# A change to a kernel

A Trainium2 kernel in raw Bass. Each change is traced through the code before it is run; then its result is given, and at the end why.

## The inputs

From the reference program:

~~~python
kernel_name = 'mk_adj_resnorm_d4_adj_r2_e7fe7d'
~~~

The reference program's inputs, by name, type and shape:

~~~text
x: float32 [2048, 256]
adj: float32 [2048, 2048]
L0_gnn_W_sa: float32 [256, 256]
L0_gnn_a_sa: float32 [1, 512]
L0_gnn_W_gcnb: float32 [256, 256]
L0_gnn_b_gcnb: float32 [256]
L0_gnn_Wa: float32 [1, 512]
L0_gnn_ba: float32 [1]
L0_gnn_Wb: float32 [1, 512]
L0_gnn_bb: float32 [1]
L1_gnn_W: float32 [8, 256, 32]
L1_gnn_b: float32 [8, 32]
L2_gnn_W: float32 [256, 256]
L2_gnn_b: float32 [256]
L3_gnn_W: float32 [256, 256]
L3_gnn_b: float32 [256]
~~~

## The kernel

This version passes the check below.

~~~python
from contextlib import ExitStack
import concourse.bass as bass
from concourse import mybir
F32 = mybir.dt.float32
F16 = mybir.dt.float16
ALU = mybir.AluOpType
ACT = mybir.ActivationFunctionType
P = 128
CI = 512
LN_EPS = 1e-5
DEN_EPS = 1e-5
DEG_EPS = 1e-8
SLOPE = 0.01
def build(nc, x, adj, W_sa, a_sa, W_gcnb, b_gcnb, Wa, ba, Wb, bb, W1, b1, W2, b2, W3, b3, out):
    N, D = x.shape
    T = N // P
    K = D // P
    C = N // CI
    TC = CI // P
    Q = T // TC
    HEADS, _, DPH = W1.shape
    LAYERS = 3
    STEPS = LAYERS * C
    HI, LO = 0, 1
    U, ONE, V = D, D + 2, D + 2
    GW = D + 4
    with ExitStack() as ctx:
        def sb(name, shape, dt=F32):
            return ctx.enter_context(nc.sbuf_tensor(name, shape, dt))
        def sem(name):
            return ctx.enter_context(nc.semaphore(name))
        adjT = sb("adjT", [P, C, T, CI], F16)
        rows = sb("rows", [P, TC * N])
        adj_in = rows[:, :].rearrange("p (s n) -> p s n", s=TC)
        xs = rows[:, :].bitcast(F16).rearrange("p (l h t d) -> p l h t d", l=2, h=2, t=T)
        x_in = sb("x_in", [P, TC, D])
        y = x_in
        xT = sb("xT", [P, K, TC, P])
        x32 = sb("x32", [P, T, D])
        h1 = sb("h1", [P, T, D + 2])
        gs = sb("gs", [P, 2, T, GW], F16)
        sl = sb("sl", [P, 2, N])
        YT = sl[:, 0, 0:K * CI].rearrange("p (k n) -> p k n", k=K)
        lr = sb("lr", [P, TC, CI])
        er = sb("er", [P, TC, CI])
        w_raw = lr[:, 0:2, :].rearrange("p l (k n) -> p l k n", k=K)
        a_bc = er[:, 0, :]
        products = er[:, 1:3, :].rearrange("p a (k d) -> p (a k) d", d=D)
        wH = sb("wH", [P, K, D + 1])
        wG = sb("wG", [P, K, GW])
        wL = sb("wL", [P, LAYERS, K, D])
        wl = sb("wl", [P, K])
        wl_rep = sb("wl_rep", [P, K, P])
        bias = sb("bias", [P, 1 + LAYERS, D])
        bab = sb("bab", [P, 2])
        ident = sb("ident", [P, P])
        srs = sb("srs", [P, 2, T])
        vab = sb("vab", [P, T, 2])
        scale = sb("scale", [P, LAYERS, T])
        bscale = sb("bscale", [P, LAYERS, T])
        btmp = sb("btmp", [P, D])
        ab = sb("ab", [P, TC, 2])
        rd = sb("rd", [P, TC])
        v = sb("v", [P, TC, D])
        st = sb("st", [P, TC, 6])
        mv = sb("mv", [P, TC, 2])
        rs = sb("rs", [P, TC])
        half = sb("half", [P, D])
        minus_half = sb("minus_half", [P, T])
        ps = ctx.enter_context(nc.psum_tensor("ps", [P, 8, CI], F32))
        H_BANK, G_BANK, X_BANK, S_BANK = 4, 5, 6, 7
        XA = TC
        Z_BANK = 4
        x_loaded = [sem(f"x_loaded{i}") for i in range(TC)]
        adj_loaded = [sem(f"adj_loaded{i}") for i in range(TC)]
        early_weights = sem("early_weights")
        late_weights = sem("late_weights")
        ident_ready = sem("ident_ready")
        tables_ready = sem("tables_ready")
        folded = sem("folded")
        w_transposed = sem("w_transposed")
        w_copied = sem("w_copied")
        x_transposed = sem("x_transposed")
        xT_copied = sem("xT_copied")
        x_kept = sem("x_kept")
        adj_transposed = sem("adj_transposed")
        act_copied = sem("act_copied")
        dve_copied = sem("dve_copied")
        hg_done = sem("hg_done")
        hg_copied = sem("hg_copied")
        g_split = sem("g_split")
        sl_done = sem("sl_done")
        sl_copied = sem("sl_copied")
        xb_done = sem("xb_done")
        xb_read = sem("xb_read")
        lr_ready = sem("lr_ready")
        exp_done = sem("exp_done")
        e_ready = sem("e_ready")
        e_used = sem("e_used")
        ab_ready = sem("ab_ready")
        ab_tanh = sem("ab_tanh")
        sum_ready = sem("sum_ready")
        sum_tanh = sem("sum_tanh")
        xn_ready = sem("xn_ready")
        hi_ready = sem("hi_ready")
        split_ready = sem("split_ready")
        var_ready = sem("var_ready")
        rs_ready = sem("rs_ready")
        dis_ready = sem("dis_ready")
        bias_temp = sem("bias_temp")
        bias_added = sem("bias_added")
        yt_done = sem("yt_done")
        yt_copied = sem("yt_copied")
        z_done = sem("z_done")
        dve_done = sem("dve_done")
        stored = sem("stored")
        x_t = x.rearrange("(t p) d -> t p d", p=P)
        adj_t = adj.rearrange("(t p) n -> t p n", p=P)
        out_c = out.rearrange("(c t p) d -> c p t d", p=P, t=TC)
        EARLY, LATE = 3 + 4 + 3, 2 + K + 3
        def split_step(s, layers=LAYERS):
            layer = s // C
            if not isinstance(layer, int):
                layer = layer.with_bounds(min_val=0, max_val=layers - 1)
            return layer, s % C
        def row(v1):
            return v1.rearrange("(a n) -> a n", a=1)
        block = ctx.enter_context(nc.Block())
        @block.sync
        def _(sp):
            def load(c, it):
                sp.dma_start(x_in[:, it, :], x_t[c * TC + it]).then_inc(x_loaded[it], 16)
            def load_adj(c, it):
                sp.dma_start(adj_in[:, it, :], adj_t[c * TC + it]).then_inc(adj_loaded[it], 16)
            for it in range(TC):
                load(0, it)
                load_adj(0, it)
            with sp.Fori(1, C) as c:
                for it in range(TC):
                    t = c * TC + it
                    sp.wait_ge(x_transposed, t - TC + 1)
                    sp.wait_ge(x_kept, t - TC + 1)
                    load(c, it)
                    sp.wait_ge(adj_transposed, Q * (t - TC + 1))
                    load_adj(c, it)
            for c in range(C):
                sp.wait_ge(xn_ready, LAYERS * T + (c + 1) * TC)
                sp.dma_start(out_c[c], x32[:, c * TC:(c + 1) * TC, :]).then_inc(stored, 16)
            sp.wait_ge(stored, 16 * C)
        @block.gpsimd
        def _(pool):
            for l, w in ((1, W2), (2, W3)):
                pool.dma_start(w_raw[:, l - 1], w.rearrange("(k p) i -> p k i", p=P)).then_inc(late_weights, 16)
            for k in range(K):
                pool.dma_start(wL[:, 0, k, :].rearrange("p (h e) -> p h e", h=HEADS),
                               W1[:, k * P:(k + 1) * P, :].rearrange("h p e -> p h e")).then_inc(late_weights, 16)
            for n, b in enumerate((b1.rearrange("h e -> (h e)"), b2, b3)):
                pool.dma_start(bias[:, n + 1, :], row(b).broadcast_to([P, D])).then_inc(late_weights, 16)
            nc.gpsimd.memset(ident[:, :], 0.0).then_inc(ident_ready, 1)
            pool.wait_ge(ident_ready, 1)
            nc.gpsimd.affine_select(out=ident[:, :], in_=ident[:, :], compare_op=ALU.not_equal, fill=1.0,
                                    base=0, pattern=[[-1, P]], channel_multiplier=1).then_inc(ident_ready, 1)
            nc.gpsimd.memset(h1[:, :, D:D + 1], 1.0)
            nc.gpsimd.memset(gs[:, HI, :, ONE:ONE + 1], 1.0)
            nc.gpsimd.memset(gs[:, HI, :, ONE + 1:GW], 0.0)
            nc.gpsimd.memset(gs[:, LO, :, ONE:GW], 0.0)
            nc.gpsimd.memset(half[:, :], 0.5)
            nc.gpsimd.memset(minus_half[:, :], -0.5)
            nc.gpsimd.memset(scale[:, 0:2, :], 1.0)
            nc.gpsimd.memset(bscale[:, 0:1, :], 1.0)
            nc.gpsimd.memset(bscale[:, 2:3, :], 1.0).then_inc(tables_ready, 1)
            pool.wait_ge(tables_ready, 1)
            with pool.Fori(0, C) as c:
                for it in range(TC):
                    pool.wait_ge(x_loaded[it], 16 * (c + 1))
                    nc.gpsimd.tensor_tensor(x32[:, bass.ds(c * TC + it, 1), :], x_in[:, it:it + 1, :],
                                            half[:, :].rearrange("p (o d) -> p o d", o=1), ALU.add).then_inc(x_kept, 1)
            pool.wait_ge(late_weights, 16 * LATE)
            pool.sem_inc(bias_added, 1)
            def inverse_root(count, a, b):
                pool.wait_ge(var_ready, count)
                nc.gpsimd.tensor_tensor(rs[:, a:b], rs[:, a:b], minus_half[:, a:b], ALU.pow).then_inc(rs_ready, 1)
            def add_bias(n, l, t):
                pool.wait_ge(split_ready, n + 1)
                pool.wait_ge(bias_added, n + 1)
                nc.gpsimd.tensor_tensor(btmp[:, :], bias[:, bass.ds(l + 1, 1), :],
                                        bscale[:, bass.ds(l, 1), bass.ds(t, 1)].broadcast_to([P, 1, D]),
                                        ALU.mult).then_inc(bias_temp, 1)
                pool.wait_ge(bias_temp, n + 1)
                nc.gpsimd.tensor_tensor(x32[:, bass.ds(t, 1), :], x32[:, bass.ds(t, 1), :], btmp[:, :],
                                        ALU.add).then_inc(bias_added, 1)
            with pool.Fori(0, C) as c:
                inverse_root(c + 1, 0, TC)
                for it in range(TC):
                    add_bias(c * TC + it, 0, c * TC + it)
            nc.gpsimd.tensor_tensor(scale[:, 2, :], scale[:, 2, :], minus_half[:, :], ALU.pow
                                    ).then_inc(dis_ready, 1)
            with pool.Fori(0, STEPS - C) as s:
                l, c = split_step(s, LAYERS - 1)
                for pair in range(TC // 2):
                    inverse_root(C + 2 * s + pair + 1, 2 * pair, 2 * pair + 2)
                    for it in (2 * pair, 2 * pair + 1):
                        add_bias(T + s * TC + it, l + 1, c * TC + it)
            with pool.Fori(STEPS - C, STEPS) as s:
                for pair in range(TC // 2):
                    inverse_root(C + 2 * s + pair + 1, 2 * pair, 2 * pair + 2)
        @block.scalar
        def _(act):
            act.dma_start(wH[:, :, 0:D], W_sa.rearrange("(k p) e -> p k e", p=P)).then_inc(early_weights, 16)
            act.dma_start(a_bc, a_sa.broadcast_to([P, 2 * D])).then_inc(early_weights, 16)
            act.dma_start(wG[:, :, 0:D], W_gcnb.rearrange("(k p) e -> p k e", p=P)).then_inc(early_weights, 16)
            for n, w in enumerate((Wa, Wb)):
                for half in range(2):
                    act.dma_start(wG[:, :, D + 2 * half + n],
                                  w[0, half * D:(half + 1) * D].rearrange("(k p) -> p k", p=P),
                                  allow_slow_non_contiguous=True).then_inc(early_weights, 16)
            for n, b in enumerate((ba, bb)):
                act.dma_start(bab[:, n:n + 1], row(b).broadcast_to([P, 1])).then_inc(early_weights, 16)
            act.dma_start(bias[:, 0, :], row(b_gcnb).broadcast_to([P, D])).then_inc(early_weights, 16)
            act.sem_inc(xT_copied, 1)
            act.sem_inc(act_copied, 2)
            act.sem_inc(hg_copied, 1)
            act.sem_inc(sl_copied, 1)
            for l in range(1, LAYERS):
                act.wait_ge(w_transposed, l)
                nc.scalar.activation(wL[:, l, :, :].rearrange("p k n -> p (k n)"), ps[:, l - 1, :],
                                     ACT.Copy).then_inc(w_copied, 1)
            with act.Fori(0, C) as c:
                for it in range(TC):
                    t = c * TC + it
                    act.wait_ge(x_transposed, t + 1)
                    nc.scalar.activation(xT[:, :, it, :], ps[:, X_BANK, 0:D].rearrange("p (k n) -> p k n", k=K),
                                         ACT.Copy).then_inc(xT_copied, 1)
                    for q in range(2):
                        act.wait_ge(adj_transposed, Q * t + q + 1)
                        nc.scalar.activation(adjT[:, bass.ds(c, 1), TC * q:TC * (q + 1), it * P:(it + 1) * P],
                                             ps[:, q, :].rearrange("p (r n) -> p r n", r=TC),
                                             ACT.Copy).then_inc(act_copied, 1)
                    act.wait_ge(hg_done, 2 * t + 1)
                    nc.scalar.activation(h1[:, bass.ds(t, 1), 0:D], ps[:, H_BANK, 0:D], ACT.Copy)
                    act.wait_ge(hg_done, 2 * t + 2)
                    nc.scalar.activation(gs[:, HI, bass.ds(t, 1), 0:U + 2], ps[:, G_BANK, 0:U + 2],
                                         ACT.Copy).then_inc(hg_copied, 1)
                act.wait_ge(sl_done, c + 1)
                nc.scalar.activation(sl[:, 0, bass.ds(c * CI, CI)], ps[:, S_BANK, :], ACT.Copy)
                nc.scalar.activation(sl[:, 1, bass.ds(c * CI, CI)], ps[:, S_BANK, :], ACT.Copy,
                                     scale=SLOPE).then_inc(sl_copied, 1)
            with act.Fori(0, C) as c:
                for jt in range(T):
                    act.wait_ge(lr_ready, c * T + jt + 1)
                    nc.scalar.activation(lr[:, jt % TC, :], lr[:, jt % TC, :], ACT.Exp,
                                         bias=srs[:, 1, jt:jt + 1], scale=-1.0).then_inc(exp_done, 1)
                    if jt == TC:
                        act.wait_ge(ab_ready, c + 1)
                        nc.scalar.activation(ab[:, :, :], ab[:, :, :], ACT.Tanh, scale=0.5).then_inc(ab_tanh, 1)
                for it in range(TC):
                    act.wait_ge(sum_ready, c * TC + it + 2)
                    nc.scalar.activation(y[:, it, :], y[:, it, :], ACT.Tanh, scale=0.5).then_inc(sum_tanh, 1)
                for it in range(TC):
                    t = c * TC + it
                    act.wait_ge(xn_ready, t + 1)
                    nc.scalar.activation(xs[:, 0, HI, bass.ds(t, 1), :], x32[:, bass.ds(t, 1), :],
                                         ACT.Copy).then_inc(hi_ready, 1)
            def evacuate(s):
                for k in range(K):
                    act.wait_ge(yt_done, K * s + k + 1)
                    nc.scalar.activation(YT[:, k, :], ps[:, bass.ds((s % 2) * K + k, 1), :],
                                         ACT.Copy).then_inc(yt_copied, 1)
            def split_hi(s):
                l, c = split_step(s, LAYERS - 1)
                for it in range(TC):
                    act.wait_ge(xn_ready, T + s * TC + it + 1)
                    nc.scalar.activation(xs[:, bass.ds((l + 1) % 2, 1), HI,
                                            bass.ds(c * TC + it, 1), :],
                                         x32[:, bass.ds(c * TC + it, 1), :], ACT.Copy,
                                         scale=scale[:, bass.ds(l + 1, 1), bass.ds(c * TC + it, 1)]
                                         ).then_inc(hi_ready, 1)
            evacuate(0)
            act.wait_ge(dis_ready, 1)
            with act.Fori(1, STEPS - C + 1) as s:
                split_hi(s - 1)
                evacuate(s)
            with act.Fori(STEPS - C + 1, STEPS) as s:
                evacuate(s)
        @block.vector
        def _(dve):
            done = [0]
            class Chain:
                def __init__(self, turn=0, per=0):
                    self.base, self.per, self.k, self.turn = done[0], per, 0, turn
                def __call__(self, ins):
                    self.k += 1
                    ins.then_inc(dve_done, 1)
                def wait(self):
                    dve.wait_ge(dve_done, self.turn * self.per + (self.base + self.k))
                def end(self, turns=1):
                    assert turns == 1 or self.k == self.per, self.k
                    done[0] = self.base + self.k * turns
            dve.sem_inc(dve_copied, 2)
            dve.sem_inc(e_ready, TC)
            dve.sem_inc(g_split, 1)
            dve.sem_inc(xb_read, 1)
            dve.sem_inc(sum_ready, 1)
            dve.wait_ge(early_weights, 16 * EARLY)
            chain = Chain()
            for k in range(K):
                nc.vector.tensor_tensor_reduce(products[:, 2 * k, :], wH[:, k, 0:D], a_bc[:, D:2 * D], 1.0, 0.0, ALU.mult, ALU.add,
                                               wH[:, k, D:D + 1])
                chain(nc.vector.tensor_tensor_reduce(products[:, 2 * k + 1, :], wH[:, k, 0:D], a_bc[:, 0:D], 1.0, 0.0, ALU.mult,
                                                     ALU.add, wl[:, k:k + 1]))
            dve.wait_ge(ident_ready, 2)
            chain.wait()
            for k in range(K):
                nc.vector.tensor_scalar(wl_rep[:, k, :], ident[:, :], 0.0, wl[:, k:k + 1], ALU.mult,
                                        ALU.add).then_inc(folded, 1)
            chain.end()
            with dve.Fori(0, C) as c:
                for it in range(TC):
                    t = c * TC + it
                    for q in range(2, 4):
                        dve.wait_ge(adj_transposed, Q * t + q + 1)
                        nc.vector.tensor_copy(adjT[:, bass.ds(c, 1), TC * q:TC * (q + 1), it * P:(it + 1) * P],
                                              ps[:, q, :].rearrange("p (r n) -> p r n", r=TC)
                                              ).then_inc(dve_copied, 1)
                    dve.wait_ge(hg_copied, t + 2)
                    nc.vector.tensor_scalar(srs[:, 0, bass.ds(t, 1)], ps[:, H_BANK, D:D + 1], 1.0 - SLOPE, None,
                                            ALU.mult)
                    nc.vector.tensor_scalar(srs[:, 1, bass.ds(t, 1)], ps[:, H_BANK, D:D + 1], -SLOPE, None,
                                            ALU.mult)
                    nc.vector.tensor_tensor(vab[:, bass.ds(t, 1), :], ps[:, G_BANK, V:V + 2], bab[:, :], ALU.add)
                    nc.vector.tensor_tensor(gs[:, LO, bass.ds(t, 1), 0:U + 2], ps[:, G_BANK, 0:U + 2],
                                            gs[:, HI, bass.ds(t, 1), 0:U + 2], ALU.subtract).then_inc(g_split, 1)
            dve.wait_ge(sl_copied, C + 1)
            dve.wait_ge(tables_ready, 1)
            dve.wait_ge(late_weights, 16 * LATE)
            dve.wait_ge(w_copied, LAYERS - 1)
            dve.wait_ge(g_split, T + 1)
            dve.wait_ge(x_kept, T)
            with dve.Fori(0, C) as c:
                chain = Chain(c, 8)
                def leaky(jt):
                    dve.wait_ge(e_ready, c * T + jt + 1)
                    nc.vector.scalar_tensor_tensor(
                        out=lr[:, jt % TC, :], in0=sl[:, 0, bass.ds(c * CI, CI)], scalar=srs[:, 0, jt:jt + 1],
                        in1=sl[:, 1, bass.ds(c * CI, CI)], op0=ALU.add, op1=ALU.max).then_inc(lr_ready, 1)
                def mask(jt):
                    dve.wait_ge(exp_done, c * T + jt + 1)
                    dve.wait_ge(e_used, c * T + jt + 1)
                    nc.vector.tensor_tensor(er[:, jt % TC, :], lr[:, jt % TC, :], adjT[:, bass.ds(c, 1), jt, :],
                                            ALU.mult).then_inc(e_ready, 1)
                leaky(0)
                leaky(1)
                for jt in range(T):
                    if jt + 2 < T:
                        leaky(jt + 2)
                    mask(jt)
                    if jt == TC - 1:
                        dve.wait_ge(xb_done, c + 1)
                        nc.vector.tensor_tensor(ab[:, :, :], ps[:, 0:TC, U:U + 2], vab[:, bass.ds(c * TC, TC), :],
                                                ALU.add).then_inc(ab_ready, 1)
                        nc.vector.tensor_copy(bscale[:, 1, bass.ds(c * TC, TC)], ps[:, 0:TC, ONE])
                        nc.vector.tensor_scalar(scale[:, 2, bass.ds(c * TC, TC)], ps[:, 0:TC, ONE], DEG_EPS, None,
                                                ALU.add)
                        for it in range(TC):
                            ins = nc.vector.tensor_tensor(y[:, it, :], ps[:, it, 0:D], bias[:, 0, :], ALU.add)
                            if it == TC - 1:
                                ins.then_inc(xb_read, 1)
                    if jt == TC + 2:
                        dve.wait_ge(ab_tanh, c + 1)
                        chain(nc.vector.tensor_scalar(ab[:, :, :], ab[:, :, :], 0.5, 0.5, ALU.mult, ALU.add))
                        chain.wait()
                        dve.wait_ge(xb_read, c + 2)
                        for it in range(TC):
                            ins = nc.vector.tensor_scalar(y[:, it, :], y[:, it, :], ab[:, it, 1:2], None, ALU.mult)
                        chain(ins)
                dve.wait_ge(e_used, (c + 1) * T + TC)
                chain(nc.vector.tensor_scalar(rd[:, :], ps[:, XA:XA + TC, D], DEN_EPS, None, ALU.add))
                chain.wait()
                chain(nc.vector.reciprocal(rd[:, :], rd[:, :]))
                chain.wait()
                chain(nc.vector.tensor_tensor(rd[:, :], rd[:, :], ab[:, :, 0], ALU.mult))
                chain.wait()
                for it in range(TC):
                    ins = nc.vector.scalar_tensor_tensor(out=y[:, it, :], in0=ps[:, XA + it, 0:D],
                                                         scalar=rd[:, it:it + 1], in1=y[:, it, :],
                                                         op0=ALU.mult, op1=ALU.add)
                    ins.then_inc(sum_ready, 1)
                for it in range(TC):
                    dve.wait_ge(sum_tanh, c * TC + it + 1)
                    ins = nc.vector.scalar_tensor_tensor(out=y[:, it, :], in0=y[:, it, :], scalar=0.5,
                                                         in1=x32[:, bass.ds(c * TC + it, 1), :],
                                                         op0=ALU.mult, op1=ALU.add)
                chain(ins)
                chain.wait()
                for it in range(TC):
                    ins = nc.vector.bn_stats(st[:, it, :], y[:, it, :])
                chain(ins)
                chain.wait()
                dve.nop(nofuse=True)
                for it in range(TC):
                    ins = nc.vector.bn_aggr(mv[:, it, :], st[:, it, :])
                chain(ins)
                chain.wait()
                nc.vector.tensor_scalar(rs[:, :], mv[:, :, 1], LN_EPS, None, ALU.add).then_inc(var_ready, 1)
                dve.wait_ge(rs_ready, c + 1)
                for it in range(TC):
                    nc.vector.tensor_scalar(x32[:, bass.ds(c * TC + it, 1), :], y[:, it, :], mv[:, it, 0:1],
                                            rs[:, it:it + 1], ALU.subtract, ALU.mult).then_inc(xn_ready, 1)
                for it in range(TC):
                    t = c * TC + it
                    dve.wait_ge(hi_ready, t + 1)
                    ins = nc.vector.tensor_tensor(xs[:, 0, LO, bass.ds(t, 1), :], x32[:, bass.ds(t, 1), :],
                                                  xs[:, 0, HI, bass.ds(t, 1), :], ALU.subtract)
                    ins.then_inc(split_ready, 1)
            chain.end(C)
            dve.wait_ge(dis_ready, 1)
            def norm(s, chain, last):
                l, c = split_step(s, LAYERS if last else LAYERS - 1)
                for pair in range(TC // 2):
                    for i in range(2):
                        it = 2 * pair + i
                        dve.wait_ge(z_done, s * TC + it + 1)
                        dve.wait_ge(bias_added, s * TC + it + 2)
                        ins = nc.vector.scalar_tensor_tensor(
                            out=v[:, it, :], in0=ps[:, Z_BANK + it, 0:D],
                            scalar=scale[:, bass.ds(l, 1), bass.ds(c * TC + it, 1)],
                            in1=x32[:, bass.ds(c * TC + it, 1), :], op0=ALU.mult, op1=ALU.add)
                    chain(ins)
                    chain.wait()
                    for i in range(2):
                        ins = nc.vector.bn_stats(st[:, 2 * pair + i, :], v[:, 2 * pair + i, :])
                    chain(ins)
                    chain.wait()
                    dve.nop(nofuse=True)
                    for i in range(2):
                        ins = nc.vector.bn_aggr(mv[:, 2 * pair + i, :], st[:, 2 * pair + i, :])
                    chain(ins)
                    chain.wait()
                    nc.vector.tensor_scalar(rs[:, 2 * pair:2 * pair + 2], mv[:, 2 * pair:2 * pair + 2, 1], LN_EPS, None,
                                            ALU.add).then_inc(var_ready, 1)
                    dve.wait_ge(rs_ready, C + 2 * s + pair + 1)
                    for i in range(2):
                        it = 2 * pair + i
                        nc.vector.tensor_scalar(x32[:, bass.ds(c * TC + it, 1), :], v[:, it, :], mv[:, it, 0:1],
                                                rs[:, it:it + 1], ALU.subtract, ALU.mult).then_inc(xn_ready, 1)
                    if last:
                        continue
                    for i in range(2):
                        it = 2 * pair + i
                        t = c * TC + it
                        dve.wait_ge(hi_ready, T + s * TC + it + 1)
                        nc.vector.scalar_tensor_tensor(
                            out=xs[:, bass.ds((l + 1) % 2, 1), LO, bass.ds(t, 1), :],
                            in0=x32[:, bass.ds(t, 1), :], scalar=scale[:, bass.ds(l + 1, 1), bass.ds(t, 1)],
                            in1=xs[:, bass.ds((l + 1) % 2, 1), HI, bass.ds(t, 1), :],
                            op0=ALU.mult, op1=ALU.subtract).then_inc(split_ready, 1)
            with dve.Fori(0, STEPS - C) as s:
                chain = Chain(s, 6)
                norm(s, chain, False)
            chain.end(STEPS - C)
            with dve.Fori(STEPS - C, STEPS) as s:
                chain = Chain(s - (STEPS - C), 6)
                norm(s, chain, True)
        @block.tensor
        def _(pe):
            pe.sem_inc(e_used, TC)
            pe.wait_ge(ident_ready, 2)
            pe.wait_ge(late_weights, 16 * LATE)
            for l in range(1, LAYERS):
                for ki in range(K):
                    for ko in range(K):
                        ins = pe.transpose(ps[:, l - 1, (ki * K + ko) * P:(ki * K + ko + 1) * P],
                                           w_raw[:, l - 1, ko, ki * P:(ki + 1) * P], ident[:, :])
                ins.then_inc(w_transposed, 1)
            pe.wait_ge(w_copied, LAYERS - 1)
            pe.wait_ge(folded, K)
            with pe.Fori(0, C) as c:
                for it in range(TC):
                    t = c * TC + it
                    pe.wait_ge(x_loaded[it], 16 * (c + 1))
                    pe.wait_ge(xT_copied, t + 1)
                    for k in range(K):
                        ins = pe.transpose(ps[:, X_BANK, k * P:(k + 1) * P], x_in[:, it, k * P:(k + 1) * P],
                                           ident[:, :])
                    ins.then_inc(x_transposed, 1)
                    pe.wait_ge(adj_loaded[it], 16 * (c + 1))
                    for q in range(Q):
                        pe.wait_ge(act_copied if q < 2 else dve_copied, 2 * t + q % 2 + 1)
                        for r in range(TC):
                            jt = q * TC + r
                            ins = pe.transpose(ps[:, q, r * P:(r + 1) * P], adj_in[:, it, jt * P:(jt + 1) * P],
                                               ident[:, :])
                        ins.then_inc(adj_transposed, 1)
                    pe.wait_ge(xT_copied, t + 2)
                    pe.wait_ge(hg_copied, t + 1)
                    pe.wait_ge(g_split, t + 1)
                    for bank, w, width in ((H_BANK, wH, D + 1), (G_BANK, wG, GW)):
                        for k in range(K):
                            ins = pe.matmul(ps[:, bank, 0:width], xT[:, k, it, :], w[:, k, :], start=(k == 0),
                                            stop=(k == K - 1))
                        ins.then_inc(hg_done, 1)
                pe.wait_ge(sl_copied, c + 1)
                for k in range(K):
                    ins = pe.matmul(ps[:, S_BANK, :], wl_rep[:, k, :], xT[:, k, :, :], start=(k == 0),
                                    stop=(k == K - 1))
                ins.then_inc(sl_done, 1)
            pe.wait_ge(act_copied, 2 * T + 2)
            pe.wait_ge(dve_copied, 2 * T + 2)
            pe.wait_ge(hg_copied, T + 1)
            pe.wait_ge(g_split, T + 1)
            pe.wait_ge(sl_copied, C + 1)
            pe.wait_ge(tables_ready, 1)
            with pe.Fori(0, C) as c:
                pe.wait_ge(xb_read, c + 1)
                for jt in range(T):
                    for it in range(TC):
                        for part in (HI, LO):
                            ins = pe.matmul(ps[:, it, 0:GW], adjT[:, bass.ds(c, 1), jt, it * P:(it + 1) * P],
                                            gs[:, part, jt, :], start=(jt == 0 and part == HI),
                                            stop=(jt == T - 1 and part == LO))
                ins.then_inc(xb_done, 1)
                pe.wait_ge(sum_ready, c * TC + 1)
                for jt in range(T):
                    pe.wait_ge(e_ready, c * T + jt + TC + 1)
                    for it in range(TC):
                        ins = pe.matmul(ps[:, XA + it, 0:D + 1], er[:, jt % TC, it * P:(it + 1) * P],
                                        h1[:, jt, 0:D + 1], start=(jt == 0), stop=(jt == T - 1))
                    ins.then_inc(e_used, 1)
            def aggregate(s, k, tiles):
                l, c = split_step(s)
                for jt in tiles:
                    for part in (HI, LO):
                        ins = pe.matmul(ps[:, bass.ds((s % 2) * K + k, 1), :],
                                        xs[:, bass.ds(l % 2, 1), part, jt, k * P:(k + 1) * P],
                                        adjT[:, bass.ds(c, 1), jt, :],
                                        start=(jt == 0 and part == HI), stop=(jt == T - 1 and part == LO))
                return ins
            def project(s):
                pe.wait_ge(yt_copied, K * (s + 1))
                pe.wait_ge(var_ready, C + 2 * s)
                for it in range(TC):
                    for k in range(K):
                        ins = pe.matmul(ps[:, Z_BANK + it, 0:D],
                                        YT[:, k, it * P:(it + 1) * P], wL[:, bass.ds(split_step(s)[0], 1), k, :],
                                        start=(k == 0), stop=(k == K - 1))
                    ins.then_inc(z_done, 1)
            FIRST, REST = range(T - TC), range(T - TC, T)
            def step(s, project_last):
                pe.wait_ge(split_ready, split_step(s)[0] * T + (T - TC))
                aggregate(s, 0, FIRST)
                if project_last:
                    project(s - 1)
                aggregate(s, 1, FIRST)
                pe.wait_ge(split_ready, split_step(s)[0] * T + T)
                for k in range(K):
                    aggregate(s, k, REST).then_inc(yt_done, 1)
            step(0, False)
            with pe.Fori(1, STEPS) as s:
                step(s, True)
            project(STEPS - 1)
_INS = ['x', 'adj', 'L0_gnn_W_sa', 'L0_gnn_a_sa', 'L0_gnn_W_gcnb', 'L0_gnn_b_gcnb', 'L0_gnn_Wa', 'L0_gnn_ba',
        'L0_gnn_Wb', 'L0_gnn_bb', 'L1_gnn_W', 'L1_gnn_b', 'L2_gnn_W', 'L2_gnn_b', 'L3_gnn_W', 'L3_gnn_b']
def kernel(**inputs):
    import numpy as _np
    import concourse.bacc as _bacc
    from concourse import mybir as _mybir
    from concourse.bass_utils import run_bass_kernel_spmd as _run
    nc = _bacc.Bacc("TRN2", target_bir_lowering=False, num_devices=1)
    arrays, args = {}, []
    for name in _INS:
        a = _np.ascontiguousarray(inputs[name])
        arrays[f"in_{name}_dram"] = a
        args.append(nc.dram_tensor(f"in_{name}_dram", a.shape, _mybir.dt.from_np(a.dtype), kind="ExternalInput").ap())
    shape = inputs['x'].shape
    args.append(nc.dram_tensor("out_0_dram", shape, _mybir.dt.float32, kind="ExternalOutput").ap())
    build(nc, *args)
    r = _run(nc, [arrays], core_ids=[0])
    return r.results[0]["out_0_dram"]
~~~

## The check

Each version is built for the chip and then run in the instruction-level simulator with its race detector on. The run must end, and the outputs must be finite and agree with the reference within bounds. A version can fail by a data race, a semaphore race, a deadlock, NaN or inf, wrong values, a read of memory that it has not written, or a refusal by the build. The simulator fills memory that was never written with NaN and refuses most reads of bytes that still belong to an earlier tile.

## Change 1, to the kernel above

~~~diff
--- before.py
+++ after.py
@@ -17,7 +17,7 @@
     K = D // P
     C = N // CI
     TC = CI // P
-    Q = T // TC
+    R = T // 2
     HEADS, _, DPH = W1.shape
     LAYERS = 3
     STEPS = LAYERS * C
@@ -43,9 +43,10 @@
         YT = sl[:, 0, 0:K * CI].rearrange("p (k n) -> p k n", k=K)
         lr = sb("lr", [P, TC, CI])
         er = sb("er", [P, TC, CI])
+        adj16 = er[:, :, :].rearrange("p s n -> p (s n)").bitcast(F16).rearrange("p (s n) -> p s n", s=2)
         w_raw = lr[:, 0:2, :].rearrange("p l (k n) -> p l k n", k=K)
-        a_bc = er[:, 0, :]
-        products = er[:, 1:3, :].rearrange("p a (k d) -> p (a k) d", d=D)
+        a_bc = lr[:, 2, :]
+        products = sl[:, 1, 0:2 * K * D].rearrange("p (k d) -> p k d", d=D)
         wH = sb("wH", [P, K, D + 1])
         wG = sb("wG", [P, K, GW])
         wL = sb("wL", [P, LAYERS, K, D])
@@ -54,6 +55,7 @@
         bias = sb("bias", [P, 1 + LAYERS, D])
         bab = sb("bab", [P, 2])
         ident = sb("ident", [P, P])
+        ident16 = sb("ident16", [P, P], F16)
         srs = sb("srs", [P, 2, T])
         vab = sb("vab", [P, T, 2])
         scale = sb("scale", [P, LAYERS, T])
@@ -74,6 +76,7 @@
         x_loaded = [sem(f"x_loaded{i}") for i in range(TC)]
         adj_loaded = [sem(f"adj_loaded{i}") for i in range(TC)]
         early_weights = sem("early_weights")
+        square_weights = sem("square_weights")
         late_weights = sem("late_weights")
         ident_ready = sem("ident_ready")
         tables_ready = sem("tables_ready")
@@ -83,6 +86,7 @@
         x_transposed = sem("x_transposed")
         xT_copied = sem("xT_copied")
         x_kept = sem("x_kept")
+        adj_cast = sem("adj_cast")
         adj_transposed = sem("adj_transposed")
         act_copied = sem("act_copied")
         dve_copied = sem("dve_copied")
@@ -116,13 +120,15 @@
         stored = sem("stored")
         x_t = x.rearrange("(t p) d -> t p d", p=P)
         adj_t = adj.rearrange("(t p) n -> t p n", p=P)
-        out_c = out.rearrange("(c t p) d -> c p t d", p=P, t=TC)
-        EARLY, LATE = 3 + 4 + 3, 2 + K + 3
+        out_p = out.rearrange("(c t p) d -> c p t d", p=P, t=2)
+        EARLY, LATE = 3 + 4 + 3, K + 3
         def split_step(s, layers=LAYERS):
             layer = s // C
             if not isinstance(layer, int):
                 layer = layer.with_bounds(min_val=0, max_val=layers - 1)
             return layer, s % C
+        def blocks(it, half):
+            return ps[:, 2 * (it % 2) + half, :].bitcast(F16).rearrange("p (r n) -> p r n", n=P)
         def row(v1):
             return v1.rearrange("(a n) -> a n", a=1)
         block = ctx.enter_context(nc.Block())
@@ -141,16 +147,14 @@
                     sp.wait_ge(x_transposed, t - TC + 1)
                     sp.wait_ge(x_kept, t - TC + 1)
                     load(c, it)
-                    sp.wait_ge(adj_transposed, Q * (t - TC + 1))
+                    sp.wait_ge(adj_cast, t - TC + 1)
                     load_adj(c, it)
-            for c in range(C):
-                sp.wait_ge(xn_ready, LAYERS * T + (c + 1) * TC)
-                sp.dma_start(out_c[c], x32[:, c * TC:(c + 1) * TC, :]).then_inc(stored, 16)
-            sp.wait_ge(stored, 16 * C)
+            for t in range(0, T, 2):
+                sp.wait_ge(xn_ready, LAYERS * T + t + 2)
+                sp.dma_start(out_p[t // 2], x32[:, t:t + 2, :]).then_inc(stored, 16)
+            sp.wait_ge(stored, 16 * (T // 2))
         @block.gpsimd
         def _(pool):
-            for l, w in ((1, W2), (2, W3)):
-                pool.dma_start(w_raw[:, l - 1], w.rearrange("(k p) i -> p k i", p=P)).then_inc(late_weights, 16)
             for k in range(K):
                 pool.dma_start(wL[:, 0, k, :].rearrange("p (h e) -> p h e", h=HEADS),
                                W1[:, k * P:(k + 1) * P, :].rearrange("h p e -> p h e")).then_inc(late_weights, 16)
@@ -160,6 +164,8 @@
             pool.wait_ge(ident_ready, 1)
             nc.gpsimd.affine_select(out=ident[:, :], in_=ident[:, :], compare_op=ALU.not_equal, fill=1.0,
                                     base=0, pattern=[[-1, P]], channel_multiplier=1).then_inc(ident_ready, 1)
+            pool.wait_ge(ident_ready, 2)
+            nc.gpsimd.tensor_copy(ident16[:, :], ident[:, :]).then_inc(ident_ready, 1)
             nc.gpsimd.memset(h1[:, :, D:D + 1], 1.0)
             nc.gpsimd.memset(gs[:, HI, :, ONE:ONE + 1], 1.0)
             nc.gpsimd.memset(gs[:, HI, :, ONE + 1:GW], 0.0)
@@ -199,8 +205,8 @@
                 l, c = split_step(s, LAYERS - 1)
                 for pair in range(TC // 2):
                     inverse_root(C + 2 * s + pair + 1, 2 * pair, 2 * pair + 2)
-                    for it in (2 * pair, 2 * pair + 1):
-                        add_bias(T + s * TC + it, l + 1, c * TC + it)
+                for it in range(TC):
+                    add_bias(T + s * TC + it, l + 1, c * TC + it)
             with pool.Fori(STEPS - C, STEPS) as s:
                 for pair in range(TC // 2):
                     inverse_root(C + 2 * s + pair + 1, 2 * pair, 2 * pair + 2)
@@ -217,6 +223,8 @@
             for n, b in enumerate((ba, bb)):
                 act.dma_start(bab[:, n:n + 1], row(b).broadcast_to([P, 1])).then_inc(early_weights, 16)
             act.dma_start(bias[:, 0, :], row(b_gcnb).broadcast_to([P, D])).then_inc(early_weights, 16)
+            for l, w in ((1, W2), (2, W3)):
+                act.dma_start(w_raw[:, l - 1], w.rearrange("(k p) i -> p k i", p=P)).then_inc(square_weights, 16)
             act.sem_inc(xT_copied, 1)
             act.sem_inc(act_copied, 2)
             act.sem_inc(hg_copied, 1)
@@ -231,11 +239,9 @@
                     act.wait_ge(x_transposed, t + 1)
                     nc.scalar.activation(xT[:, :, it, :], ps[:, X_BANK, 0:D].rearrange("p (k n) -> p k n", k=K),
                                          ACT.Copy).then_inc(xT_copied, 1)
-                    for q in range(2):
-                        act.wait_ge(adj_transposed, Q * t + q + 1)
-                        nc.scalar.activation(adjT[:, bass.ds(c, 1), TC * q:TC * (q + 1), it * P:(it + 1) * P],
-                                             ps[:, q, :].rearrange("p (r n) -> p r n", r=TC),
-                                             ACT.Copy).then_inc(act_copied, 1)
+                    act.wait_ge(adj_transposed, 2 * t + 1)
+                    nc.scalar.activation(adjT[:, bass.ds(c, 1), 0:R, it * P:(it + 1) * P], blocks(it, 0),
+                                         ACT.Copy).then_inc(act_copied, 1)
                     act.wait_ge(hg_done, 2 * t + 1)
                     nc.scalar.activation(h1[:, bass.ds(t, 1), 0:D], ps[:, H_BANK, 0:D], ACT.Copy)
                     act.wait_ge(hg_done, 2 * t + 2)
@@ -291,8 +297,8 @@
                 def __call__(self, ins):
                     self.k += 1
                     ins.then_inc(dve_done, 1)
-                def wait(self):
-                    dve.wait_ge(dve_done, self.turn * self.per + (self.base + self.k))
+                def wait(self, back=0):
+                    dve.wait_ge(dve_done, self.turn * self.per + (self.base + self.k - back))
                 def end(self, turns=1):
                     assert turns == 1 or self.k == self.per, self.k
                     done[0] = self.base + self.k * turns
@@ -314,22 +320,30 @@
                 nc.vector.tensor_scalar(wl_rep[:, k, :], ident[:, :], 0.0, wl[:, k:k + 1], ALU.mult,
                                         ALU.add).then_inc(folded, 1)
             chain.end()
-            with dve.Fori(0, C) as c:
-                for it in range(TC):
-                    t = c * TC + it
-                    for q in range(2, 4):
-                        dve.wait_ge(adj_transposed, Q * t + q + 1)
-                        nc.vector.tensor_copy(adjT[:, bass.ds(c, 1), TC * q:TC * (q + 1), it * P:(it + 1) * P],
-                                              ps[:, q, :].rearrange("p (r n) -> p r n", r=TC)
-                                              ).then_inc(dve_copied, 1)
-                    dve.wait_ge(hg_copied, t + 2)
-                    nc.vector.tensor_scalar(srs[:, 0, bass.ds(t, 1)], ps[:, H_BANK, D:D + 1], 1.0 - SLOPE, None,
-                                            ALU.mult)
-                    nc.vector.tensor_scalar(srs[:, 1, bass.ds(t, 1)], ps[:, H_BANK, D:D + 1], -SLOPE, None,
-                                            ALU.mult)
-                    nc.vector.tensor_tensor(vab[:, bass.ds(t, 1), :], ps[:, G_BANK, V:V + 2], bab[:, :], ALU.add)
-                    nc.vector.tensor_tensor(gs[:, LO, bass.ds(t, 1), 0:U + 2], ps[:, G_BANK, 0:U + 2],
-                                            gs[:, HI, bass.ds(t, 1), 0:U + 2], ALU.subtract).then_inc(g_split, 1)
+            def cast(c, it):
+                dve.wait_ge(adj_loaded[it], 16 * (c + 1))
+                nc.vector.tensor_copy(adj16[:, it % 2, :], adj_in[:, it, :]).then_inc(adj_cast, 1)
+            def tile(c, it, cast_next):
+                t = c * TC + it
+                dve.wait_ge(adj_transposed, 2 * t + 2)
+                nc.vector.tensor_copy(adjT[:, bass.ds(c, 1), R:T, it * P:(it + 1) * P],
+                                      blocks(it, 1)).then_inc(dve_copied, 1)
+                if cast_next:
+                    cast(c + (it + 1) // TC, (it + 1) % TC)
+                dve.wait_ge(hg_copied, t + 2)
+                nc.vector.tensor_scalar(srs[:, 0, bass.ds(t, 1)], ps[:, H_BANK, D:D + 1], 1.0 - SLOPE, None,
+                                        ALU.mult)
+                nc.vector.tensor_scalar(srs[:, 1, bass.ds(t, 1)], ps[:, H_BANK, D:D + 1], -SLOPE, None,
+                                        ALU.mult)
+                nc.vector.tensor_tensor(vab[:, bass.ds(t, 1), :], ps[:, G_BANK, V:V + 2], bab[:, :], ALU.add)
+                nc.vector.tensor_tensor(gs[:, LO, bass.ds(t, 1), 0:U + 2], ps[:, G_BANK, 0:U + 2],
+                                        gs[:, HI, bass.ds(t, 1), 0:U + 2], ALU.subtract).then_inc(g_split, 1)
+            cast(0, 0)
+            with dve.Fori(0, C - 1) as c:
+                for it in range(TC):
+                    tile(c, it, True)
+            for it in range(TC):
+                tile(C - 1, it, it + 1 < TC)
             dve.wait_ge(sl_copied, C + 1)
             dve.wait_ge(tables_ready, 1)
             dve.wait_ge(late_weights, 16 * LATE)
@@ -416,56 +430,52 @@
             dve.wait_ge(dis_ready, 1)
             def norm(s, chain, last):
                 l, c = split_step(s, LAYERS if last else LAYERS - 1)
-                for pair in range(TC // 2):
-                    for i in range(2):
-                        it = 2 * pair + i
+                pairs = [(0, 1), (2, 3)]
+                dve.wait_ge(xn_ready, T + s * TC)
+                for n, pair in enumerate(pairs):
+                    for it in pair:
                         dve.wait_ge(z_done, s * TC + it + 1)
                         dve.wait_ge(bias_added, s * TC + it + 2)
-                        ins = nc.vector.scalar_tensor_tensor(
+                        chain(nc.vector.scalar_tensor_tensor(
                             out=v[:, it, :], in0=ps[:, Z_BANK + it, 0:D],
                             scalar=scale[:, bass.ds(l, 1), bass.ds(c * TC + it, 1)],
-                            in1=x32[:, bass.ds(c * TC + it, 1), :], op0=ALU.mult, op1=ALU.add)
+                            in1=x32[:, bass.ds(c * TC + it, 1), :], op0=ALU.mult, op1=ALU.add))
+                    for it in pair:
+                        chain.wait(1 - it % 2)
+                        chain(nc.vector.bn_stats(st[:, it, :], v[:, it, :]))
+                    chain.wait()
+                    dve.nop(nofuse=True)
+                    for it in pair:
+                        ins = nc.vector.bn_aggr(mv[:, it, :], st[:, it, :])
                     chain(ins)
                     chain.wait()
-                    for i in range(2):
-                        ins = nc.vector.bn_stats(st[:, 2 * pair + i, :], v[:, 2 * pair + i, :])
-                    chain(ins)
-                    chain.wait()
-                    dve.nop(nofuse=True)
-                    for i in range(2):
-                        ins = nc.vector.bn_aggr(mv[:, 2 * pair + i, :], st[:, 2 * pair + i, :])
-                    chain(ins)
-                    chain.wait()
-                    nc.vector.tensor_scalar(rs[:, 2 * pair:2 * pair + 2], mv[:, 2 * pair:2 * pair + 2, 1], LN_EPS, None,
+                    nc.vector.tensor_scalar(rs[:, 2 * n:2 * n + 2], mv[:, 2 * n:2 * n + 2, 1], LN_EPS, None,
                                             ALU.add).then_inc(var_ready, 1)
-                    dve.wait_ge(rs_ready, C + 2 * s + pair + 1)
-                    for i in range(2):
-                        it = 2 * pair + i
+                for n, pair in enumerate(pairs):
+                    dve.wait_ge(rs_ready, C + 2 * s + n + 1)
+                    for it in pair:
                         nc.vector.tensor_scalar(x32[:, bass.ds(c * TC + it, 1), :], v[:, it, :], mv[:, it, 0:1],
                                                 rs[:, it:it + 1], ALU.subtract, ALU.mult).then_inc(xn_ready, 1)
-                    if last:
-                        continue
-                    for i in range(2):
-                        it = 2 * pair + i
-                        t = c * TC + it
-                        dve.wait_ge(hi_ready, T + s * TC + it + 1)
-                        nc.vector.scalar_tensor_tensor(
-                            out=xs[:, bass.ds((l + 1) % 2, 1), LO, bass.ds(t, 1), :],
-                            in0=x32[:, bass.ds(t, 1), :], scalar=scale[:, bass.ds(l + 1, 1), bass.ds(t, 1)],
-                            in1=xs[:, bass.ds((l + 1) % 2, 1), HI, bass.ds(t, 1), :],
-                            op0=ALU.mult, op1=ALU.subtract).then_inc(split_ready, 1)
+                for it in range(0 if last else TC):
+                    t = c * TC + it
+                    dve.wait_ge(hi_ready, T + s * TC + it + 1)
+                    nc.vector.scalar_tensor_tensor(
+                        out=xs[:, bass.ds((l + 1) % 2, 1), LO, bass.ds(t, 1), :],
+                        in0=x32[:, bass.ds(t, 1), :], scalar=scale[:, bass.ds(l + 1, 1), bass.ds(t, 1)],
+                        in1=xs[:, bass.ds((l + 1) % 2, 1), HI, bass.ds(t, 1), :],
+                        op0=ALU.mult, op1=ALU.subtract).then_inc(split_ready, 1)
             with dve.Fori(0, STEPS - C) as s:
-                chain = Chain(s, 6)
+                chain = Chain(s, 10)
                 norm(s, chain, False)
             chain.end(STEPS - C)
             with dve.Fori(STEPS - C, STEPS) as s:
-                chain = Chain(s - (STEPS - C), 6)
+                chain = Chain(s - (STEPS - C), 10)
                 norm(s, chain, True)
         @block.tensor
         def _(pe):
             pe.sem_inc(e_used, TC)
-            pe.wait_ge(ident_ready, 2)
-            pe.wait_ge(late_weights, 16 * LATE)
+            pe.wait_ge(ident_ready, 3)
+            pe.wait_ge(square_weights, 16 * (LAYERS - 1))
             for l in range(1, LAYERS):
                 for ki in range(K):
                     for ko in range(K):
@@ -483,13 +493,12 @@
                         ins = pe.transpose(ps[:, X_BANK, k * P:(k + 1) * P], x_in[:, it, k * P:(k + 1) * P],
                                            ident[:, :])
                     ins.then_inc(x_transposed, 1)
-                    pe.wait_ge(adj_loaded[it], 16 * (c + 1))
-                    for q in range(Q):
-                        pe.wait_ge(act_copied if q < 2 else dve_copied, 2 * t + q % 2 + 1)
-                        for r in range(TC):
-                            jt = q * TC + r
-                            ins = pe.transpose(ps[:, q, r * P:(r + 1) * P], adj_in[:, it, jt * P:(jt + 1) * P],
-                                               ident[:, :])
+                    pe.wait_ge(adj_cast, t + 1)
+                    for half in range(2):
+                        pe.wait_ge(dve_copied if half else act_copied, t + 1)
+                        for jt in range(half * R, (half + 1) * R):
+                            ins = pe.transpose(blocks(it, half)[:, jt % R, :],
+                                               adj16[:, it % 2, jt * P:(jt + 1) * P], ident16[:, :])
                         ins.then_inc(adj_transposed, 1)
                     pe.wait_ge(xT_copied, t + 2)
                     pe.wait_ge(hg_copied, t + 1)
@@ -504,8 +513,8 @@
                     ins = pe.matmul(ps[:, S_BANK, :], wl_rep[:, k, :], xT[:, k, :, :], start=(k == 0),
                                     stop=(k == K - 1))
                 ins.then_inc(sl_done, 1)
-            pe.wait_ge(act_copied, 2 * T + 2)
-            pe.wait_ge(dve_copied, 2 * T + 2)
+            pe.wait_ge(act_copied, T + 2)
+            pe.wait_ge(dve_copied, T + 2)
             pe.wait_ge(hg_copied, T + 1)
             pe.wait_ge(g_split, T + 1)
             pe.wait_ge(sl_copied, C + 1)
@@ -544,12 +553,13 @@
                                         YT[:, k, it * P:(it + 1) * P], wL[:, bass.ds(split_step(s)[0], 1), k, :],
                                         start=(k == 0), stop=(k == K - 1))
                     ins.then_inc(z_done, 1)
-            FIRST, REST = range(T - TC), range(T - TC, T)
+            START, FIRST, REST = range(TC), range(T - TC), range(T - TC, T)
             def step(s, project_last):
                 pe.wait_ge(split_ready, split_step(s)[0] * T + (T - TC))
-                aggregate(s, 0, FIRST)
+                aggregate(s, 0, START)
                 if project_last:
                     project(s - 1)
+                aggregate(s, 0, FIRST[TC:])
                 aggregate(s, 1, FIRST)
                 pe.wait_ge(split_ready, split_step(s)[0] * T + T)
                 for k in range(K):
~~~

### Trace

**Step 1. Hunks in order.**
- `Q = T // TC` becomes `R = T // 2`.
- `adj16` is an F16 view of `er`. `a_bc` moves to `lr[:, 2]` and `products` to `sl[:, 1]`.
- `ident16` and the semaphores `square_weights` and `adj_cast` are added.
- `out_p` stores pairs of tiles. `LATE = K + 3`. `blocks(it, half)` is an F16 view of banks 0..3.
- SP gates `load_adj` on `adj_cast` and makes `T // 2` stores.
- Pool drops the `w_raw` loads, adds the `ident16` copy, and moves `add_bias` after both `inverse_root` calls.
- ACT loads `w_raw` and copies half 0 of each adjacency tile.
- DVE gets `wait(back)`, `cast`, `tile`, and a new `norm` with 10 chain counts.
- PE transposes in F16, changes waits, and splits `aggregate(s, 0, …)` around `project`.

**Step 2. Shapes.** `w_raw` splits 512 columns into K rows of D, so K=2 and D=256. The old copies used q=0..3 with Q=T/4, so T=16, N=2048, C=4, STEPS=12, R=8. `adj16`: 4*512 fp32 is 4096 halves, or 2 slots of 2048. `blocks`: one 2 KiB bank is 1024 halves, or 8 blocks of 128. `products` needs 1024 of `sl`'s 2048 columns; `a_bc` needs 512. All fit. No use of `Q` or `out_c` remains.

**Step 3. SBUF space, as the total is near the limit.** Bytes per partition:
- adjT 65536, rows 32768, x_in 4096, xT 4096, x32 16384: 122880.
- h1 16512, gs 16640, sl 16384, lr 8192, er 8192: 188800.
- wH 2056, wG 2080, wL 6144, wl_rep 1024, bias 4096, ident 512: 204712.
- btmp 1024, v 4096, half 1024: 210856. The small ones (wl, bab, srs, vab, scale, bscale, ab, rd, st, mv, rs, minus_half) add 912: 211768.

`ident16` adds 256, giving 212024. The Trainium skill's SBUF page gives about 208 KiB usable; about 800 bytes remain. Rounding the odd sizes to 32 bytes costs about 104. It fits.

**Step 4. Moved scratch.** Can ACT's write of `sl[:, 1, …]` meet DVE's `products` write? ACT waits `sl_done`; PE issues that matmul after `pe.wait_ge(folded, K)`; DVE raises `folded` after `chain.wait()`. Ordered. `a_bc` in `lr[:, 2]` is read by DVE after `early_weights`, and DVE itself first overwrites that row in `leaky(2)`. `w_raw` occupies rows 0 and 1: DMA, then `square_weights` 32 at PE, `w_transposed`, `w_copied`, and DVE waits `w_copied` 2 before `leaky(0)`. Ordered.

**Step 5. The dropped `late_weights` wait on PE.** Who orders `wL[:, 0]` before `project(0)`? DVE waits `16 * LATE` = 80, and five DMAs (2 + 3) raise it to exactly 80. PE's `step(0)` waits `split_ready`, raised by DVE after that wait. Closed there.

**Step 6. `ident16`.** Pool waits `ident_ready` 2, copies, raises 3; PE waits 3. DVE's wait for 2 still means the select is complete, since one engine raises all three in sequence.

**Step 7. `adj16` slots.**
- `cast(0, 0)` fills slot 0 after `adj_loaded[0]` ≥ 16. PE tile 0 waits `adj_cast` 1.
- `tile(0, 0)` waits `adj_transposed` 2, then casts tile 1 into slot 1. Tile 1's turn waits 4 and casts tile 2 into slot 0, whose reader, tile 0, finished at 2.
- At it=3, c=0: `cast(1, 0)` waits `adj_loaded[0]` ≥ 32. SP's `load_adj(1, 0)` needs `adj_cast` ≥ 1, already reached. No cycle.
- The last trip, `tile(3, 3, False)`, casts nothing: 1+12+3 = 16 casts. It waits `adj_transposed` 32, so all reads of `er` end before `mask(0)` writes it.

`rows` is later reused as `xs`; ACT's write follows `xn_ready` from DVE, which comes after every cast.

**Step 8. PSUM banks 0..3.** Tile t half 0 waits `act_copied >= t + 1`. With the initial 2, that means tiles 0..t-2 are copied, and t-2 is the last user of the same bank pair. For t=0 and 1 the wait passes at once, after `w_copied` 2 freed banks 0 and 1. At t=15: 16, so 14 copies, tiles 0..13. `dve_copied` is alike. ACT reads even banks and DVE odd ones, while PE fills the other pair: no collision. Final waits T + 2 = 18 equal 2 + 16.

Are 2-byte transposes legal? The Trainium skill's PSUM page says transposes write the input dtype uncast, and pairs land right with unit step, even runs and 4-byte starts. Each block is 128 halves at a multiple of 256 bytes. ACT and DVE may read F16 there.

**Step 9. `norm` counts.** Each pair has 2 + 2 + 1 chained instructions, so 10 in all, matching `Chain(s, 10)`. For it=0, k=2 and `wait(1)` asks for 1, the first `v`. For it=1, k=3 and `wait(0)` asks for 3, covering both `v` rows and the first `bn_stats`. Pair 1 runs from 5: `wait(1)` at k=7 asks for 6, which is `v[:, 2]`. Increments are by DVE only, in sequence. Reuse of `v` and `mv` from the previous step is closed by `dve.wait_ge(xn_ready, T + s * TC)`; s=0 gives 16, the count left by the first layer.

**Step 10. Pool against DVE.** DVE raises `var_ready` for both pairs before waiting on `rs_ready`; Pool runs both `inverse_root` calls, then `add_bias`. With s=0 Pool waits 5, 6, then `split_ready` 17..20, which DVE raises after `hi_ready`. ACT's `split_hi(0)` needs only `xn_ready` 17..20. The step needing that bias is s=4, waiting `bias_added` ≥ 18, met by n=16. No cycle. Pool powering `rs[:, 2:4]` while DVE reads `rs[:, 0:2]` is disjoint.

**Step 11. PE `step`.** Tiles run 0..3, `project(s - 1)`, 4..11, then 12..15: each once, with start at jt 0 and stop at 15. The open group sits in banks 0..3 and `project` in 4..7. At s=4 the first wait is 28, requiring norms 0..2; `project(3)` follows, then 32 requires norm 3. It advances. `project` overwrites the Z banks after `var_ready` C + 2s, raised after all four reads of the previous step.

**Step 12. Stores.** The last layer begins at `xn_ready` 48; pair t waits 48 + t + 2, the last 64, which equals 16 + 48. `stored` reaches 128. No later instruction writes those `x32` tiles.

**Step 13. Weighing.** No fault was met. The riskiest new access is the `adj16` overlay on `er` with two-slot reuse; `dve.wait_ge(adj_transposed, 2 * t + 2)` before each cast closes it. The remaining doubt is the narrow SBUF margin. The forecast is a pass.

Verdict before the run: it passes the check (chance of passing: 88 in 100).

### Result

The version passed the check.

## Why change 1 passed

A near version failed with a data race:

~~~text
RaceCondition: Single-core race (core 0)
WRITE(v) without proper synchronization with prior op READ(v) which is DVE instruction #585, but this WRITE is only synchronized with DVE instructions through #584.
[cut]
~~~

From that version to this one:

~~~diff
--- before.py
+++ after.py
@@ -432,4 +432,5 @@
                 l, c = split_step(s, LAYERS if last else LAYERS - 1)
                 pairs = [(0, 1), (2, 3)]
+                dve.wait_ge(xn_ready, T + s * TC)
                 for n, pair in enumerate(pairs):
                     for it in pair:
~~~

The riskiest place is the reuse of `v` between trips of `norm`. The change moves all four normalising reads of `v` to the tail, so the next trip's first write, to `v[:, 0, :]`, follows with no chain wait between.

In the passing kernel, each pair's reads were followed by the other pair's `chain.wait()` calls before that pair's rows were rewritten.

In the earlier layers the tail's `hi_ready` waits still order the reads, since ACT raises `hi_ready` after waiting on `xn_ready`. With `last` true the split loop runs zero times, and `z_done` and `bias_added` lead back no further than the previous trip's `var_ready`. That increment precedes the tail reads.

The near version lacked only `dve.wait_ge(xn_ready, T + s * TC)`. Its message names WRITE(v) against READ(v), "#585", ordered only "through #584". The read is likely the tail's first, of `v[:, 0, :]`, in a last-layer trip. With the line, the trip at s=9 waits for 52: 16 from the first layer and 36 from nine steps.

The deciding rule comes from the message: an earlier DVE read needs a wait or an explicit drain even before a DVE write. The vector page states wrong data from a missing semaphore between two DVE instructions only for read-after-write; a chip run of the near version is not run.

The trace in hindsight. The forecast was right. Step 9 decided it: it named the reuse of `v` from the previous step and quoted the `xn_ready` wait that closes it. It did not say why the last layer alone depends on that line, or that the old pair order had given the same protection.

No step's conclusion is false. One clause of Step 8 is too narrow: PE does not fill only "the other pair", since ACT may read the even bank after `adj_transposed` reaches 2t + 1 while PE still fills the odd bank of the same pair; the banks differ, so there is still no collision. The recount agrees: 212024 bytes, 16 casts, 10 chained instructions a trip, `xn_ready` 64 and `stored` 128.

The pass settles the doubt about SBUF space for the build. No step rested on left-out lines.

To carry over. When a loop body is regrouped so that the last reads of a buffer move to its tail, check what orders them before the next trip's first write, including the trips where a conditional tail with its waits is skipped.
